# A change to a kernel

A Trainium2 kernel in Tile. Each change is traced through the code before it is run; then its result is given, and at the end why.

## The inputs

From the reference program:

~~~python
kernel_name = 'mk_adj_preln_d2_adj_512_4bbcff'
def setup_inputs(seed: int = 0):
    np.random.seed(seed)
    _w = jnp.asarray
    def _rec_inputs():
        import jax
        import jax.numpy as jnp
        _gk = jax.random.key(seed)
        x = -0.0003929 + 0.9999 * jax.random.normal(jax.random.fold_in(_gk, 1), (128, 128, 512), jnp.float32)
        _w = (1.0 + jnp.arange(128, dtype=jnp.float32)) ** -0.5
        _w = _w / _w.mean()
        _pij = jnp.clip(0.0625 * _w[:, None] * _w[None, :], 0.0, 1.0)
        _a = jax.random.uniform(jax.random.fold_in(_gk, 2), (128, 128)) < _pij
        _a = jnp.logical_or(_a, jnp.eye(128, dtype=bool))
        _af = _a.astype(jnp.float32)
        _af = _af * jax.random.uniform(jax.random.fold_in(_gk, 3), (128, 128), jnp.float32, 0.05, 1)
        adj = _af
        return x, adj
    x, adj = _rec_inputs()
    def _L0_gnn_setup():
        import jax, jax.numpy as jnp
        import numpy as np
        B, N, D, O = (8, 4096, 512, 512)
        key = jax.random.key(seed)
        k1, k2, k3, k4 = jax.random.split(key, 4)
        x = jax.random.normal(k1, (B, N, D), dtype=jnp.float32)
        adj = jax.random.uniform(k2, (N, N), dtype=jnp.float32)
        weight = jax.random.normal(k3, (D, O), dtype=jnp.float32) * 0.02
        bias = jax.random.normal(k4, (O,), dtype=jnp.float32) * 0.02
        return {'x': x, 'adj': adj, 'weight': weight, 'bias': bias}
    _L0_gnn_all = _L0_gnn_setup()
    _L0_gnn_in = {k: v for k, v in _L0_gnn_all.items() if k in ('weight', 'bias', )}
    del _L0_gnn_all
    def _L1_gnn_setup():
        import jax, jax.numpy as jnp
        import numpy as np
        B, N, D, H = (16, 1025, 512, 8)
        LN_EPS = 1e-05
        def _make_mask(key, n):
            n_proto = n - 1
            adj = jax.random.bernoulli(key, 0.03, (n_proto, n_proto)).astype(jnp.float32)
            adj = jnp.clip(adj + adj.T + jnp.eye(n_proto, dtype=jnp.float32), 0.0, 1.0)
            mask = jnp.zeros((n, n), dtype=jnp.float32)
            mask = mask.at[0, :].set(1.0).at[:, 0].set(1.0)
            mask = mask.at[1:, 1:].set(adj)
            return mask
        key = jax.random.key(seed)
        ks = jax.random.split(key, 7)
        s = 1.0 / np.sqrt(D)
        return {'x': jax.random.normal(ks[0], (B, N, D), dtype=jnp.float32), 'w_qkv': jax.random.uniform(ks[1], (D, 3 * D), dtype=jnp.float32, minval=-s, maxval=s), 'w_proj': jax.random.uniform(ks[2], (D, D), dtype=jnp.float32, minval=-s, maxval=s), 'b_proj': jnp.zeros((D,), dtype=jnp.float32), 'ln_gamma': jnp.ones((D,), dtype=jnp.float32), 'ln_beta': jnp.zeros((D,), dtype=jnp.float32), 'attn_mask': _make_mask(ks[3], N)}
    _L1_gnn_all = _L1_gnn_setup()
    _L1_gnn_in = {k: v for k, v in _L1_gnn_all.items() if k in ('w_qkv', 'w_proj', 'b_proj', 'ln_gamma', 'ln_beta', )}
    del _L1_gnn_all
    return {
        "x": x,
        "adj": adj,
        "L0_gnn_weight": _L0_gnn_in["weight"],
        "L0_gnn_bias": _L0_gnn_in["bias"],
        "L1_gnn_w_qkv": _L1_gnn_in["w_qkv"],
        "L1_gnn_w_proj": _L1_gnn_in["w_proj"],
        "L1_gnn_b_proj": _L1_gnn_in["b_proj"],
        "L1_gnn_ln_gamma": _L1_gnn_in["ln_gamma"],
        "L1_gnn_ln_beta": _L1_gnn_in["ln_beta"],
    }
~~~

## The kernel

This version passes the check below.

~~~python
import heapq
from contextlib import ExitStack
import concourse.bass as bass
import concourse.tile as tile
from concourse import mybir
from concourse.masks import make_identity
from concourse._compat import with_exitstack
F32 = mybir.dt.float32
AF = mybir.ActivationFunctionType
ALU = mybir.AluOpType
AX = mybir.AxisListType
P = 128
EPS = 1e-5
MASKED = 1e30
@with_exitstack
def kernel_body(
    ctx: ExitStack,
    tc: tile.TileContext,
    x: bass.AP,
    adj: bass.AP,
    w0: bass.AP,
    b0: bass.AP,
    w_qkv: bass.AP,
    w_proj: bass.AP,
    b_proj: bass.AP,
    gamma: bass.AP,
    beta: bass.AP,
    out: bass.AP,
):
    nc = tc.nc
    B, N, D = x.shape
    H = 8
    HD = D // H
    C = D // P
    G = 4
    Q, R = 4, 32
    F = D // 2
    assert N == P and HD * 2 == P and B % G == 0
    scale = HD ** -0.5
    const = ctx.enter_context(tc.tile_pool(name="const", bufs=1))
    work = ctx.enter_context(tc.tile_pool(name="work", bufs=2))
    stat = ctx.enter_context(tc.tile_pool(name="stat", bufs=8))
    dram = ctx.enter_context(tc.tile_pool(name="dram", bufs=3, space=bass.MemoryType.DRAM))
    psum = ctx.enter_context(tc.tile_pool(name="psum", bufs=1, space=bass.MemoryType.PSUM))
    ctx.enter_context(tc.manual_schedule())
    X, H0, YT, X1, X1D, H1, H1T, WQ, QKT, V, S, PT, OT, O, X1B, LEFT0, LEFT1, LEFT2 = ({} for _ in range(18))
    def load(i):
        X[i] = work.tile([P, D], F32, name="x", bufs=6)
        nc.sync.dma_start(out=X[i], in_=x[i])
    for i in range(2):
        load(i)
    adj_sb = const.tile([P, P], F32)
    nc.sync.dma_start(out=adj_sb, in_=adj)
    w0_sb = const.tile([P, 7, 2, F], F32)
    wp_sb = const.tile([P, 7, 2, F], F32)
    b0_b = const.tile([P, D], F32)
    bp_b = const.tile([P, D], F32)
    gamma_b = const.tile([P, D], F32)
    beta_b = const.tile([P, D], F32)
    def block(w, row, col):
        return w[row * F:(row + 1) * F, col:col + F].rearrange("(c p) o -> p c o", p=P)
    def load_square(w_sb, w):
        for k, row, col in ((0, 0, 0), (4, 0, F), (5, 1, 0), (3, 1, F)):
            nc.sync.dma_start(out=w_sb[:, k], in_=block(w, row, col))
    def broadcast(t, src):
        nc.sync.dma_start(out=t, in_=src.partition_broadcast(P))
    def combine(eng, b11, b12, b21, b22, t1, t2, t3, t4):
        eng.tensor_tensor(t1, b12, b11, op=ALU.subtract)
        eng.tensor_tensor(t2, b22, t1, op=ALU.subtract)
        eng.tensor_tensor(t3, b22, b12, op=ALU.subtract)
        eng.tensor_tensor(t4, b21, t2, op=ALU.subtract)
    def combine_square(eng, w):
        combine(eng, w[:, 0], w[:, 4], w[:, 5], w[:, 3], w[:, 1], w[:, 2], w[:, 4], w[:, 6])
    load_square(w0_sb, w0)
    for i in range(2, 4):
        load(i)
    broadcast(b0_b, b0)
    KINDS = range(3)
    def qkv_block(kind, row, col):
        return block(w_qkv, row, 2 * D + col * F if kind == 2 else col * D + kind * F)
    SUMS = {(kind, k): dram.tile([P, 2, F], F32, name=f"wt{kind}{k}", bufs=1) for kind in KINDS for k in (1, 2, 4, 6)}
    def weight_tile(name, **kw):
        return work.tile([P, 2, F], F32, name=name, **kw)
    def combine_qkv(eng, kind):
        b = []
        for row, col in ((0, 0), (0, 1), (1, 0), (1, 1)):
            t = weight_tile("wq", bufs=5)
            nc.sync.dma_start(out=t, in_=qkv_block(kind, row, col))
            b.append(t)
        sums = [work.tile([P, D], F32, name=n, bufs=b_).rearrange("p (c o) -> p c o", c=2)
                for n, b_ in (("o", 3), ("o", 3), ("t", 2), ("t", 2))]
        combine(eng, *b, *sums)
        for k, t in zip((1, 2, 4, 6), sums):
            nc.sync.dma_start(out=SUMS[kind, k], in_=t)
    def fetch(g, kind, k):
        t = WQ[g, kind, k] = weight_tile("wq", bufs=5)
        plain = {0: (0, 0), 3: (1, 1), 5: (1, 0)}
        nc.sync.dma_start(out=t, in_=qkv_block(kind, *plain[k]) if k in plain else SUMS[kind, k])
    ident = const.tile([P, P], F32)
    make_identity(nc, ident)
    minus_half = const.tile([P, 1], F32)
    nc.vector.memset(minus_half, -0.5)
    adjT = const.tile([P, P], F32)
    maskb = const.tile([P, P], F32)
    def turn_adj():
        pa = psum.tile([P, P], F32, tag="at", name="pa", bufs=2)
        nc.tensor.transpose(pa, adj_sb, ident)
        nc.scalar.copy(adjT, pa)
    def make_mask():
        edge = const.tile([P, P], F32)
        some = const.tile([P, 1], F32)
        nc.vector.tensor_scalar(edge, adj_sb, 0.0, None, op0=ALU.not_equal)
        nc.vector.tensor_reduce(some, edge, AX.X, ALU.max)
        nc.vector.reciprocal(some, some)
        nc.vector.tensor_scalar(some, some, 0.0, None, op0=ALU.mult)
        nc.vector.tensor_scalar(edge, edge, 1.0, MASKED, op0=ALU.subtract, op1=ALU.mult)
        nc.vector.tensor_scalar(maskb, edge, some, None, op0=ALU.add)
    def stats_of(src):
        st = stat.tile([P, nc.vector.BN_STATS_DIM], F32, name="st")
        nc.vector.bn_stats(st, src)
        mv = stat.tile([P, nc.vector.BN_AGGR_DIM], F32, name="mv")
        nc.vector.bn_aggr(mv, st)
        ve = stat.tile([P, 1], F32, name="ve")
        nc.vector.tensor_scalar(ve, mv[:, 1:2], EPS, None, op0=ALU.add)
        rs = stat.tile([P, 1], F32, name="rs")
        nc.gpsimd.tensor_tensor(rs, ve, minus_half, op=ALU.pow)
        return mv[:, 0:1], rs
    def relu_norm(dst, src, mean, rs):
        shift = stat.tile([P, 1], F32, name="shift")
        nc.vector.tensor_scalar(shift, mean, rs, -1.0, op0=ALU.mult, op1=ALU.mult)
        nc.scalar.activation(dst, src, AF.Relu, bias=shift, scale=rs)
    def exchange(t, dst, src):
        w = src.shape[2]
        d = dram.tile([P, Q, w], F32, name=f"d{w}")
        nc.sync.dma_start(out=d, in_=src)
        put(t + 3, exchange_back, dst, d)
    def exchange_back(dst, d):
        for q in range(Q):
            nc.sync.dma_start(out=dst[q * R:(q + 1) * R, :, :],
                              in_=d[:, q, :].rearrange("(n r) w -> r n w", n=Q))
    def left_factors(t, gap, a11, a12, a21, a22, name):
        s1, s2, s3, s4 = (work.tile(list(a11.shape), F32, name=f"{name}{k}", bufs=1) for k in range(4))
        def combine(k, *a):
            put(t + k * gap, lambda: nc.gpsimd.tensor_tensor(*a[:3], op=a[3]))
        combine(0, s1, a21, a22, ALU.add)
        combine(1, s2, s1, a11, ALU.subtract)
        combine(2, s4, a12, s2, ALU.subtract)
        combine(3, s3, a11, a21, ALU.subtract)
        return a11, s1, s2, s4, s3, a12, a22
    PLAN = (("x", "start", 0), ("y", "start", 3), ("x", "start", 1), ("y", "add", 1), ("x", "add", 3),
            ("z", "add", 0), ("x", "start", 2))
    def seven(tags, product, start, results, after):
        banks = {}
        for k, (b, how, n) in enumerate(PLAN):
            t = yield
            first = k in (0, 1, 5)
            if first:
                banks[b] = psum.tile([P, 2, F], F32, tag=tags[b], name=f"p{tags[b]}", bufs=2 if b == "z" else 1)
            product(k, banks[b], first, k in (3, 5, 6))
            if how == "start":
                put(t + after, start, n, banks[b])
            else:
                put(t + after, add, results[n], banks[b])
    def add(c, p):
        nc.vector.tensor_tensor(c, p.rearrange("p a f -> p (a f)")[:, :c.shape[1]] if len(c.shape) == 2 else p, c,
                                op=ALU.add)
    def norm0(i, t):
        x_ = X[i]
        h0 = H0[i] = work.tile([P, D], F32, name="h0", bufs=2)
        mv, rs = stats_of(x_)
        put(t + 3.5, relu_norm, h0, x_, mv, rs)
        put(t + 5, lambda: nc.gpsimd.tensor_tensor(x_, x_, b0_b, op=ALU.add))
    def mix(i, t):
        p = psum.tile([P, C, P], F32, tag="at", name="pmix", bufs=2)
        for c in range(C):
            nc.tensor.matmul(p[:, c, :], lhsT=H0[i][:, c * P:(c + 1) * P], rhs=adjT, start=True, stop=True)
        del H0[i]
        if i % 2 == 0:
            YT[i // 2] = work.tile([P, C, 2, P], F32, name="yT")
        put(t + 1, nc.scalar.copy, YT[i // 2][:, :, i % 2, :], p)
    def pair_left(j, t, src, left, name):
        y = src.pop(j)
        left[j] = left_factors(t, 1.7, y[:, 0:2, 0, :], y[:, 2:4, 0, :], y[:, 0:2, 1, :], y[:, 2:4, 1, :], name)
    def pair_chain(left, w_sb, tiles, addend):
        def product(k, p, first, last):
            for c in range(2):
                nc.tensor.matmul(p[:, 0, :], lhsT=left[k][:, c, :], rhs=w_sb[:, k, c, :], start=first and c == 0,
                                 stop=last and c == 1, skip_group_check=True)
        results = [t[:, n * F:(n + 1) * F] for t in tiles for n in range(2)]
        def start(n, p):
            nc.vector.tensor_tensor(results[n], p[:, 0, :], addend[n // 2][:, n % 2 * F:(n % 2 + 1) * F], op=ALU.add)
        return seven({"x": "d0", "y": "d1", "z": "z"}, product, start, results, 1.0)
    def layer0(j):
        for b in (2 * j, 2 * j + 1):
            X1[b] = work.tile([P, D], F32, name="x1", bufs=3)
        return pair_chain(LEFT0.pop(j), w0_sb, (X1[2 * j], X1[2 * j + 1]), (X.pop(2 * j), X.pop(2 * j + 1)))
    def norm1(i, t):
        put(t + 3.5, norm1_out, i, t + 3.5, *stats_of(X1[i]))
    def norm1_out(i, t, mean, rs):
        h1 = work.tile([P, Q, C, R], F32, name="h1")
        relu_norm(h1.rearrange("p q c r -> p c q r"), X1[i].rearrange("p (c q r) -> p c q r", c=C, q=Q),
                  mean, rs)
        H1[i] = work.tile([P, Q, C * R], F32, name="h1x")
        exchange(t + 1.5, H1[i], h1.rearrange("p q c r -> p q (c r)"))
        nc.gpsimd.tensor_tensor(X1[i], X1[i], beta_b, op=ALU.add)
        X1D[i] = dram.tile([P, D], F32, name="x1d", bufs=16)
        nc.sync.dma_start(out=X1D[i], in_=X1.pop(i))
    def flip(i):
        g, j = divmod(i, G)
        if j == 0:
            H1T[g] = work.tile([P, C, G, P], F32, name="h1T")
        nc.vector.transpose(H1T[g][:, :, j, :].rearrange("p c (q r) -> p q c r", q=Q),
                            H1.pop(i).rearrange("p q (c r) -> p q c r", c=C))
    def group_left(g, t):
        h = H1T.pop(g)
        LEFT1[g] = left_factors(t, 2.8, h[:, 0:2, 0:2, :], h[:, 2:4, 0:2, :], h[:, 0:2, 2:4, :], h[:, 2:4, 2:4, :], "hsum")
    def qkv(g, kind):
        if kind == 0:
            QKT[g] = [work.tile([P, 2 * C, 2, P], F32, name="qkT", bufs=3) for _ in range(2)]
        if kind == 2:
            V[g] = [work.tile([P, 2, D], F32, name="v", bufs=3) for _ in range(2)]
            results = [t[:, :, n * F:(n + 1) * F] for t in V[g] for n in range(2)]
        else:
            results = [t[:, n * C + 2 * kind:n * C + 2 * kind + 2].rearrange("p m b n -> p m (b n)")
                       for t in QKT[g] for n in range(2)]
        def product(k, p, first, last):
            left, w = LEFT1[g][k], WQ.pop((g, kind, k))
            for half in range(2):
                for c in range(2):
                    if kind == 2:
                        lhsT, rhs = left[:, c, half, :], w[:, c, :]
                    else:
                        lhsT, rhs = w[:, c, half * P:(half + 1) * P], left[:, c].rearrange("p b n -> p (b n)")
                    nc.tensor.matmul(p[:, half, :], lhsT=lhsT, rhs=rhs, start=first and half == 0 and c == 0,
                                     stop=last and c == 1, skip_group_check=True)
        def start(n, p):
            nc.scalar.copy(results[n], p)
        odd = (3 * g + kind) % 2
        return seven({"x": f"c{odd}", "y": f"c{1 - odd}", "z": "z"}, product, start, results, 1.9)
    def scores(i, t):
        g, j = divmod(i, G)
        qk = QKT[g][j // 2]
        ps = [psum.tile([P, C, P], F32, tag="at", name=f"ps{e}", bufs=2) for e in range(2)]
        for c in range(C):
            for e in range(2):
                r = slice(e * HD, (e + 1) * HD)
                nc.tensor.matmul(ps[e][:, c, :], lhsT=qk[r, c, j % 2, :], rhs=qk[r, C + c, j % 2, :],
                                 start=True, stop=True)
        put(t + 1.2, softmax_mask, i, t + 1.2, ps)
    def softmax_mask(i, t, ps):
        s = work.tile([P, 2 * C, P], F32, name="s", bufs=1)
        m4 = maskb.unsqueeze(1).to_broadcast([P, C, P])
        for e in range(2):
            nc.vector.tensor_tensor(s[:, e * C:(e + 1) * C, :], ps[e], m4, op=ALU.add)
        mx = stat.tile([P, H], F32, name="mx")
        nc.vector.tensor_reduce(mx, s, AX.X, ALU.max)
        nc.vector.tensor_scalar(mx, mx, -scale, None, op0=ALU.mult)
        put(t + 3, softmax_exp, i, t + 3, s, mx)
    def softmax_exp(i, t, s, shift):
        e = work.tile([P, Q, H, R], F32, name="e", bufs=1)
        sm = stat.tile([P, H], F32, name="sm")
        def exps(heads):
            for h in heads:
                nc.scalar.activation(e[:, :, h, :], s[:, h, :].rearrange("p (q r) -> p q r", q=Q), AF.Exp,
                                     bias=shift[:, h:h + 1], scale=scale, accum_out=sm[:, h:h + 1])
        exps(range(H // 2))
        put(t + 2, exps, range(H // 2, H))
        put(t + 4.2, softmax_divide, i, t + 4.2, e, sm)
    def softmax_divide(i, t, e, sm):
        nc.vector.reciprocal(sm, sm)
        nc.gpsimd.tensor_tensor(e, e, sm.unsqueeze(1).unsqueeze(3).to_broadcast([P, Q, H, R]), op=ALU.mult)
        S[i] = work.tile([P, Q, H * R], F32, name="sx", bufs=1)
        exchange(t + 2, S[i], e.rearrange("p q h r -> p q (h r)"))
    def flip_probs(i):
        PT[i] = work.tile([P, 2 * C, P], F32, name="pT", bufs=1)
        nc.vector.transpose(PT[i].rearrange("p h (q r) -> p q h r", q=Q),
                            S.pop(i).rearrange("p q (h r) -> p q h r", h=H))
    def attend(i, t):
        v = V[i // G][i % G // 2][:, i % 2, :]
        p = psum.tile([P, C, P], F32, tag="at", name="po", bufs=2)
        for c in range(C):
            for e in range(2):
                h = (2 * c + e) * HD
                nc.tensor.matmul(p[e * HD:(e + 1) * HD, c, :], lhsT=v[:, h:h + HD],
                                 rhs=PT[i][:, e * C + c, :], start=True, stop=True)
        del PT[i]
        if i % 2 == 0:
            OT[i // 2] = work.tile([P, C, 2, P], F32, name="oT")
        put(t + 1.2, nc.scalar.copy, OT[i // 2][:, :, i % 2, :], p)
    def project(j):
        for b in (2 * j, 2 * j + 1):
            O[b] = work.tile([P, D], F32, name="o", bufs=3)
        return pair_chain(LEFT2.pop(j), wp_sb, (O[2 * j], O[2 * j + 1]), (bp_b, bp_b))
    def reload(i):
        X1B[i] = work.tile([P, D], F32, name="x1b", bufs=2)
        nc.sync.dma_start(out=X1B[i], in_=X1D.pop(i))
    def finish(i, t):
        o = O.pop(i)
        mean, rs = stats_of(o)
        t_ = work.tile([P, D], F32, name="t", bufs=2)
        nc.vector.scalar_tensor_tensor(t_, o, mean, gamma_b, op0=ALU.subtract, op1=ALU.mult)
        nc.gpsimd.tensor_tensor(o, o, X1B.pop(i), op=ALU.add)
        put(t + 6, finish_out, i, t_, rs, o)
    def finish_out(i, t_, rs, o):
        nc.vector.scalar_tensor_tensor(t_, t_, rs, o, op0=ALU.mult, op1=ALU.add)
        nc.sync.dma_start(out=out[i], in_=t_)
    SLOT, FILL, DRAIN = 18.2, 7.0, 10.0
    BEGIN, END = -3, B - 3
    later, count = [], [0]
    def put(t, f, *a):
        count[0] += 1
        heapq.heappush(later, (t, count[0], f, a))
    def when(i, part):
        n = SLOT if BEGIN <= i < END else FILL if i < BEGIN else DRAIN
        s = (i * SLOT if BEGIN <= i <= END else BEGIN * SLOT + (i - BEGIN) * FILL if i < BEGIN
             else END * SLOT + (i - END) * DRAIN)
        return s + part * n
    def at(i, part, f, n, top=B, timed=True):
        if 0 <= n < top:
            t = when(i, part)
            put(t, f, n, *((t,) if timed else ()))
    def run(make, times):
        c = []
        def step(t, k):
            if k == 0:
                c.append(make())
                next(c[0])
            try:
                c[0].send(t)
            except StopIteration:
                pass
        for k, t in enumerate(times):
            put(t, step, t, k)
    PAIR = (0.155, 0.30, 0.40, 0.54, 0.685, 0.79, 0.935)
    for i in range(-11, B + 4):
        at(i, 0.0, load, i + 13, timed=False)
        at(i, 0.0, scores, i)
        at(i, 0.35, mix, i + 10)
        at(i, 0.45, flip_probs, i - 1, timed=False)
        at(i, 0.52, norm0, i + 11)
        at(i, 0.735, attend, i - 1)
        if i % 2 == 0:
            j = (i + 8) // 2
            if 0 <= j < B // 2:
                put(when(i - 1, 0.35) + 2, pair_left, j, when(i - 1, 0.35) + 2, YT, LEFT0, "ysum")
                run(lambda j=j: layer0(j), [when(i, p) for p in PAIR])
                at(i, 0.97, norm1, 2 * j)
                at(i + 1, 0.3, norm1, 2 * j + 1)
            for b in (i + 6, i + 7):
                at(i, 0.57 + 0.05 * (b % 2), flip, b, timed=False)
        else:
            j = (i - 3) // 2
            if 0 <= j < B // 2:
                put(when(i - 1, 0.735) + 2, pair_left, j, when(i - 1, 0.735) + 2, OT, LEFT2, "osum")
                run(lambda j=j: project(j), [when(i, p) for p in PAIR])
                at(i, 0.5, reload, 2 * j, timed=False)
                at(i, 0.8, reload, 2 * j + 1, timed=False)
                at(i, 0.97, finish, 2 * j)
                at(i + 1, 0.3, finish, 2 * j + 1)
    steps = []
    for g in range(B // G):
        i = g * G - 3
        put(when(i - 1, 0.72), group_left, g, when(i - 1, 0.72))
        times = [when(i + n, p) for n in range(G) for p in (0.06, 0.205, 0.445, 0.59, 0.84) + ((0.97,) if n == 3 else ())]
        for kind in KINDS:
            run(lambda g=g, kind=kind: qkv(g, kind), times[7 * kind:7 * kind + 7])
        steps += [(t, g, n // 7, n % 7) for n, t in enumerate(times)]
    for n, (t, *a) in enumerate(steps):
        put(steps[n - 4][0] + 0.1 if n >= 4 else t - 10, fetch, *a)
    put(when(-11, 0.3), combine_square, nc.vector, w0_sb)
    put(when(-10, 0.2), turn_adj)
    put(when(-9, 0.9), make_mask)
    for kind in KINDS:
        put(when(-9 + kind, 0.1), combine_qkv, nc.gpsimd if kind else nc.vector, kind)
    put(when(-6, 0.5), load_square, wp_sb, w_proj)
    for t, src in ((beta_b, beta), (bp_b, b_proj), (gamma_b, gamma)):
        put(when(-8, 0.5), broadcast, t, src)
    put(when(-3, 0.5), combine_square, nc.gpsimd, wp_sb)
    while later:
        t, _, f, a = heapq.heappop(later)
        f(*a)
_INS = ["x", "adj", "L0_gnn_weight", "L0_gnn_bias", "L1_gnn_w_qkv", "L1_gnn_w_proj", "L1_gnn_b_proj",
        "L1_gnn_ln_gamma", "L1_gnn_ln_beta"]
_OUTS = [((128, 128, 512), "float32")]
def kernel(**inputs):
    import numpy as _np
    import concourse.bacc as _bacc
    import concourse.tile as _tile
    from concourse import mybir as _mybir
    from concourse.bass_utils import run_bass_kernel_spmd as _run
    nc = _bacc.Bacc("TRN2", target_bir_lowering=False, num_devices=1)
    arrays, args = {}, []
    for name in _INS:
        a = _np.ascontiguousarray(inputs[name])
        arrays[f"in_{name}_dram"] = a
        args.append(nc.dram_tensor(f"in_{name}_dram", a.shape, _mybir.dt.from_np(a.dtype), kind="ExternalInput").ap())
    for i, (shape, dtype) in enumerate(_OUTS):
        dt = _mybir.dt.from_np(_np.dtype(dtype))
        args.append(nc.dram_tensor(f"out_{i}_dram", shape, dt, kind="ExternalOutput").ap())
    with _tile.TileContext(nc) as tc:
        kernel_body(tc, *args)
    r = _run(nc, [arrays], core_ids=[0])
    got = tuple(r.results[0][f"out_{i}_dram"] for i in range(len(_OUTS)))
    return got[0]
~~~

## The check

Each version is built for the chip and then run in the instruction-level simulator with its race detector on. The run must end, and the outputs must be finite and agree with the reference within bounds. A version can fail by a data race, a semaphore race, a deadlock, NaN or inf, wrong values, a read of memory that it has not written, or a refusal by the build. The simulator fills memory that was never written with NaN and refuses most reads of bytes that still belong to an earlier tile. Tile gives a tile its slot at its first write; tiles of one tag take their slots in the order in which the code first writes them, while other ready work may be reordered; a deadlock over slots is found when the kernel is built. The race detector takes semaphore waits and drains, with what follows from them, as order. Queue order serves between TensorE's matmuls and transposes, except in the row-tile case below; on another engine it does not order a compute instruction's write after an earlier compute instruction's read, whatever the distance. It also counts as data races, when nothing orders them, two engines on one PSUM bank and 32-partition quadrant, reads included; two matmuls from different row tiles of one tiling mode into one bank and quadrant; and two Pool instructions in which different Q7 cores both read or both write the same 16 partitions, the cores being counted from each operand's start partition. A wait on an engine's compute instruction covers its earlier compute instructions. Most reads of SBUF or PSUM bytes last written under another tensor's name are refused, padding included.

## Change 1, to the kernel above

~~~diff
--- before.py
+++ after.py
@@ -79,21 +79,18 @@
     def qkv_block(kind, row, col):
         return block(w_qkv, row, 2 * D + col * F if kind == 2 else col * D + kind * F)
     SUMS = {(kind, k): dram.tile([P, 2, F], F32, name=f"wt{kind}{k}", bufs=1) for kind in KINDS for k in (1, 2, 4, 6)}
-    def weight_tile(name, **kw):
-        return work.tile([P, 2, F], F32, name=name, **kw)
-    def combine_qkv(eng, kind):
-        b = []
-        for row, col in ((0, 0), (0, 1), (1, 0), (1, 1)):
-            t = weight_tile("wq", bufs=5)
-            nc.sync.dma_start(out=t, in_=qkv_block(kind, row, col))
-            b.append(t)
-        sums = [work.tile([P, D], F32, name=n, bufs=b_).rearrange("p (c o) -> p c o", c=2)
-                for n, b_ in (("o", 3), ("o", 3), ("t", 2), ("t", 2))]
-        combine(eng, *b, *sums)
-        for k, t in zip((1, 2, 4, 6), sums):
-            nc.sync.dma_start(out=SUMS[kind, k], in_=t)
+    def combine_qkv(t, kind):
+        bs, ts = ([work.tile([P, 2, 2, F], F32, name=n, bufs=1) for n in names] for names in (("sx", "pT"), ("s", "e")))
+        bs, ts = ([t_[:, n] for t_ in ts_ for n in range(2)] for ts_ in (bs, ts))
+        for n, b in enumerate(bs):
+            nc.sync.dma_start(out=b, in_=qkv_block(kind, n // 2, n % 2))
+        def sums():
+            combine(nc.vector, *bs, *ts)
+            for k, t_ in zip((1, 2, 4, 6), ts):
+                nc.sync.dma_start(out=SUMS[kind, k], in_=t_)
+        put(t, sums)
     def fetch(g, kind, k):
-        t = WQ[g, kind, k] = weight_tile("wq", bufs=5)
+        t = WQ[g, kind, k] = work.tile([P, 2, F], F32, name="wq", bufs=5)
         plain = {0: (0, 0), 3: (1, 1), 5: (1, 0)}
         nc.sync.dma_start(out=t, in_=qkv_block(kind, *plain[k]) if k in plain else SUMS[kind, k])
     ident = const.tile([P, P], F32)
@@ -367,15 +364,15 @@
         steps += [(t, g, n // 7, n % 7) for n, t in enumerate(times)]
     for n, (t, *a) in enumerate(steps):
         put(steps[n - 4][0] + 0.1 if n >= 4 else t - 10, fetch, *a)
-    put(when(-11, 0.3), combine_square, nc.vector, w0_sb)
+    put(when(-10, 0.3), combine_square, nc.vector, w0_sb)
     put(when(-10, 0.2), turn_adj)
-    put(when(-9, 0.9), make_mask)
-    for kind in KINDS:
-        put(when(-9 + kind, 0.1), combine_qkv, nc.gpsimd if kind else nc.vector, kind)
+    put(when(-8, 0.9), make_mask)
+    for kind, t in enumerate((when(-9, 0.2), when(-4, 0.0), when(-2, 0.1))):
+        put(t, combine_qkv, t + 7, kind)
     put(when(-6, 0.5), load_square, wp_sb, w_proj)
     for t, src in ((beta_b, beta), (bp_b, b_proj), (gamma_b, gamma)):
-        put(when(-8, 0.5), broadcast, t, src)
-    put(when(-3, 0.5), combine_square, nc.gpsimd, wp_sb)
+        put(when(-7, 0.5), broadcast, t, src)
+    put(when(-1, 0.5), combine_square, nc.gpsimd, wp_sb)
     while later:
         t, _, f, a = heapq.heappop(later)
         f(*a)
~~~

### Trace

1. The diff, hunk by hunk.
 - `weight_tile` is removed and `fetch` builds its "wq" tile inline with the same shape and `bufs=5`.
 - `combine_qkv` takes a time. It loads four blocks into tags "sx" and "pT", and defers the combine, now always on `nc.vector`, which writes tags "s" and "e" and stores to `SUMS`. Tags "wq", "o" and "t" lose those users.
 - `combine_square` of `w0_sb` moves from `when(-11, 0.3)` to `when(-10, 0.3)`.
 - `make_mask` moves from `when(-9, 0.9)` to `when(-8, 0.9)`.
 - `combine_qkv` runs at `when(-9, 0.2)`, `when(-4, 0.0)` and `when(-2, 0.1)`, with the sums 7 later.
 - The broadcasts of `beta_b`, `bp_b` and `gamma_b` move from `when(-8, 0.5)` to `when(-7, 0.5)`.
 - `combine_square` of `wp_sb` moves from `when(-3, 0.5)` to `when(-1, 0.5)`.

2. The time base. BEGIN is -3 and SLOT is 18.2, so `when(-3, 0)` is -54.6. For i < -3, `when(i, p)` is -54.6 + (i + 3) * 7 + 7p. The loop `heapq.heappop(later)` calls the functions in time order, so these numbers decide the order in which the code writes the instructions.

3. Shapes and aliasing in `combine_qkv`. `[P, 2, 2, F]` holds 1024 floats per partition. The other users are "sx" `[P, 4, 256]`, "pT" `[P, 8, 128]`, "s" `[P, 8, 128]` and "e" `[P, 4, 8, 32]`, also 1024 each, so no slot grows. `t_[:, n]` is `[P, 2, F]`, matching `qkv_block` and `SUMS`. Both generators evaluate their outermost iterable at once, so the second line reads the old `bs` and `ts`. Order n = 0..3 gives (0,0), (0,1), (1,0), (1,1), which are b11, b12, b21, b22. Outputs lie in tiles apart from the inputs, and t1 and t2 are written before they are read. All operands are SBUF fp32 on VectorE. This place is sound.

4. Do the single-buffer tags collide with the softmax? Kind 0 loads at -96.6 + 1.4 = -95.2 and sums at -88.2. Kind 1 loads at -61.6 and sums at -54.6. Kind 2 loads at -36.4 + 1.82 = -34.58 and sums at -27.58. The first `softmax_mask` is at 1.2, and "e", "sx" and "pT" follow later. Each kind's tiles have had all their readers written before the next kind's loads, so slot reuse runs forward with no cycle visible.

5. Are `SUMS` written before `fetch` reads them? Step 1 is at `when(-3, 0.205)` = -50.87, so its fetch is at -60.87, after kind 0's -88.2. Step 8 (kind 1, k = 1) is fetched after `steps[4]`, `when(-3, 0.84)` = -39.31, thus at -39.21, after -54.6. Step 15 (kind 2, k = 1) follows `steps[11]`, `when(-1, 0.205)` = -14.47, thus at -14.37, after -27.58. All three come after their writes.

6. Is `w0_sb` combined before use? `combine_square` is now at -103.6 + 2.1 = -101.5. `layer0(0)` starts at i = -8, `when(-8, 0.155)` = -89.6 + 1.085 = -88.515. Closed by 13 units. `wp_sb` is loaded at -75.6 + 3.5 = -72.1 and combined at -18.2 + 9.1 = -9.1, while `project(0)` runs at i = 3, beyond 54.6. Closed as well.

7. Is the mask ready? `make_mask` is at -89.6 + 6.3 = -83.3, the first read of `maskb` at 1.2, and `adj_sb` is loaded at the top. Closed.

8. Are the broadcasts still before their readers? They are issued at `when(-7, 0.5)` = -82.6 + 3.5 = -79.1. `gamma_b` is read in `finish` and `bp_b` in the `start` of `project`, both after 54.6. `beta_b` is read in `norm1_out`: `nc.gpsimd.tensor_tensor(X1[i], X1[i], beta_b, op=ALU.add)`. When does that first run?

9. In the main loop at i = -8, i is even and j = (-8 + 8) // 2 = 0, so `at(i, 0.97, norm1, 2 * j)` is placed at -89.6 + 6.79 = -82.81. Then `put(t + 3.5, norm1_out, i, t + 3.5, *stats_of(X1[i]))` places `norm1_out(0)` at -79.31. The broadcast is at -79.1. The pop order is therefore `norm1_out(0)` first and `broadcast(beta_b, beta)` after it, by 0.21.

10. Could another write cover `beta_b` earlier? The only lines naming it are its `const.tile([P, D], F32)`, this broadcast and the read in `norm1_out`. The tile has no memset. Before the change the broadcast stood at `when(-8, 0.5)` = -86.1, ahead of the read by 6.79, so the old order held. Could the automatic dependencies reverse it? Dependencies come from the order in which the code writes accesses: the read at -79.31 has no earlier writer, and the later DMA becomes a write after a read, which cannot feed it. `norm1_out(1)`, placed from `at(i + 1, 0.3, ...)` at -82.6 + 2.1 + 3.5 = -77.0, does follow the broadcast. So only item 0 is affected, on every schedule.

11. Forecast. The new `combine_qkv` and the other moved calls close with room. The certain fault is the first read of `beta_b`, which precedes its only write, so the GpSimd add reads bytes that nothing has written under that name. That should be met as a read of unwritten memory, before any later effect such as NaN in the output for item 0. A refusal during building, because the tile has no slot at its first read, is a lesser possibility that the printed lines do not settle.

Verdict before the run: it reads memory that it has not written, or goes out of bounds (chance of passing: 4 in 100).

### Result

The version read memory that it had not written, or went out of bounds.

~~~text
RuntimeError: Attempt to read data for sbuf tensor beta_b_82 (id: 14) accessed memory that's uninitialized
~~~

## Trying a fix

Steps 8 to 10 of the trace found it. The message names `beta_b_82`, the tile `beta_b`: `norm1_out(0)` reads it at -79.31, ahead of its broadcast at -79.1. The moved broadcast line is the fault; a repair can place it before -79.31, which `when(-7, 0.2)` does at -81.2.

~~~diff
--- before.py
+++ after.py
@@ -372,5 +372,5 @@
     put(when(-6, 0.5), load_square, wp_sb, w_proj)
     for t, src in ((beta_b, beta), (bp_b, b_proj), (gamma_b, gamma)):
-        put(when(-7, 0.5), broadcast, t, src)
+        put(when(-7, 0.2), broadcast, t, src)
     put(when(-1, 0.5), combine_square, nc.gpsimd, wp_sb)
     while later:
~~~

The broadcast is now written at -81.2, ahead of the first read of `beta_b` at -79.31, so Tile sees a write followed by a read. `gamma_b` and `bp_b` are read only after 54.6. No tile or slot is added, and the const tiles have no earlier user for which the DMA could wait. What remains is a fault hidden behind the first, in the reused tags "sx", "pT", "s" and "e"; their written order shows none. Chance of passing: 91 in 100.

The patched version passed the check.

The run confirms that the change passes once the broadcasts stand at -81.2; it tested no other hunk alone, and it was not on a chip. The patch cures the fault: the load precedes the add by 1.89 units. It gives up 2.1 units of the delay, for `bp_b` and `gamma_b` too, though their readers did not need it; they still load later than before the change. No other place needs mending.

## Why change 1 failed

The rule is that the bytes of a tile that a compute instruction such as this GpSimd add reads must be written before that read in program order; it comes from the code's order and the run's message. Before the change, `when(-8, 0.5)` put the load 6.79 units ahead of the add. A chip (not run) could be harmed too, unless the bytes there happened to equal the all-zero `ln_beta`: by the code, unloaded bytes would be added to `X1[0]` and carried through `X1D[0]` into `out[0]`.

The trace in hindsight. Steps 9 and 10 decided it, and both hold. The result settles the doubt left in step 11, whether the build would refuse the tile at its first read: the build gave a program, and the run stopped at the read of uninitialized memory that was forecast. The closings of steps 3 to 7, on the moved `combine_qkv`, `combine_square` and `make_mask`, are supported by the patched version, which differs only in the broadcast time. No step rested on lines left out.

To carry over. When setup work is moved in a kernel whose instruction order comes from computed times, compute the new time of each moved write, whether a load or a computation, and compare it with the earliest read of what it writes, including reads that a callback places a few units after its own start.
